# Key-value running sums: per-head diagonal blocks read straight from PSUM, in place of a block mask and a staging tile

A Trainium2 kernel in raw Bass, reviewed for correctness before it was run.

## The reference

~~~python
import numpy as np
import jax
import jax.numpy as jnp
def _softmax(x, axis=-1):
    return jax.nn.softmax(x, axis=axis)
def _gelu(x):
    return jax.nn.gelu(x, approximate=True)
def _silu(x):
    return jax.nn.silu(x)
def _sigmoid(x):
    return jax.nn.sigmoid(x)
def _layernorm(x, axis=-1, eps=1e-05):
    m = jnp.mean(x, axis=axis, keepdims=True)
    v = jnp.var(x, axis=axis, keepdims=True)
    return (x - m) / jnp.sqrt(v + eps)
def _scatter_add(tgt, idx, src, axis=0):
    return tgt.at[idx].add(src)
def _segment_sum(src, seg, n):
    return jax.ops.segment_sum(src, seg, n)
kernel_name = 'mk_vit_tower_d1_tok_img1024_r4_a1b711'
def setup_inputs(seed: int=0):
    np.random.seed(seed)
    _w = jnp.asarray
    def _rec_inputs():
        import jax
        import jax.numpy as jnp
        _rk = jax.random.key(seed)
        x = -0.000125008 + 0.999885 * jax.random.normal(jax.random.fold_in(_rk, 1), (16, 512, 256, 4), jnp.float32)
        return x
    x = _rec_inputs()
    def _L0_tok_setup():
        import jax, jax.numpy as jnp
        import numpy as np
        key = jax.random.key(seed)
        k1, k2, k3 = jax.random.split(key, 3)
        B, H, I, O, Dp1 = (4, 512, 256, 256, 4)
        x = jax.random.normal(k1, (B, H, I, Dp1), dtype=jnp.float32)
        weight = 0.1 * jax.random.normal(k2, (O, Dp1), dtype=jnp.float32)
        weighted_sum = 0.1 * jax.random.normal(k3, (O, I), dtype=jnp.float32)
        return {'x': x, 'weight': weight, 'weighted_sum': weighted_sum}
    _L0_tok_all = _L0_tok_setup()
    _L0_tok_in = {k: v for k, v in _L0_tok_all.items() if k in ('weight', 'weighted_sum')}
    del _L0_tok_all
    def _L0_attn_setup():
        import jax, jax.numpy as jnp
        import numpy as np
        B, S, D, H, DH, FF = (2, 1024, 256, 16, 64, 1024)
        def _ln(x, g, b):
            m = x.mean(-1, keepdims=True)
            v = ((x - m) ** 2).mean(-1, keepdims=True)
            return (x - m) * jax.lax.rsqrt(v + 1e-05) * g + b
        def _phi(x, proj):
            return jax.nn.elu(x @ proj) + 1.0
        key = jax.random.key(seed)
        ks = jax.random.split(key, 10)
        s = 0.02
        return {'x': jax.random.normal(ks[0], (B, S, D), jnp.float32), 'wq': jax.random.normal(ks[1], (D, H * DH), jnp.float32) * s, 'wk': jax.random.normal(ks[2], (D, H * DH), jnp.float32) * s, 'wv': jax.random.normal(ks[3], (D, H * DH), jnp.float32) * s, 'wo': jax.random.normal(ks[4], (H * DH, D), jnp.float32) * s, 'proj': jax.random.normal(ks[5], (DH, DH), jnp.float32) / np.sqrt(DH).astype(np.float32), 'w1': jax.random.normal(ks[6], (D, FF), jnp.float32) * s, 'b1': jnp.zeros((FF,), jnp.float32), 'w2': jax.random.normal(ks[7], (FF, D), jnp.float32) * s, 'b2': jnp.zeros((D,), jnp.float32), 'g1': jnp.ones((D,), jnp.float32), 'beta1': jnp.zeros((D,), jnp.float32), 'g2': jnp.ones((D,), jnp.float32), 'beta2': jnp.zeros((D,), jnp.float32)}
    _L0_attn_all = _L0_attn_setup()
    _L0_attn_in = {k: v for k, v in _L0_attn_all.items() if k in ('wq', 'wk', 'wv', 'wo', 'proj', 'w1', 'b1', 'w2', 'b2', 'g1', 'beta1', 'g2', 'beta2')}
    del _L0_attn_all
    def _L0_ffn_setup():
        import jax, jax.numpy as jnp
        import numpy as np
        B, S, H = (2, 512, 256)
        E_DYN, E_FIX = (8, 1)
        I_DYN, I_FIX = (128, 512)
        TOP_K = 4
        TOP_P = 0.75
        JITTER_EPS = 0.1
        CAPACITY_FACTOR = 1.25
        MIN_CAPACITY = 4
        def _sparse_mixer(scores):
            T = scores.shape[0]
            rows = jnp.arange(T)
            masked_scores = scores
            mults, sels = ([], [])
            for _ in range(TOP_K):
                thr = jnp.max(masked_scores, axis=-1, keepdims=True)
                sel = jnp.argmax(masked_scores, axis=-1)
                factor = jnp.maximum(jnp.abs(scores), jnp.abs(thr))
                jmask = (thr - scores) / factor > 2.0 * JITTER_EPS
                gates = jax.nn.softmax(jnp.where(jmask, -jnp.inf, masked_scores), axis=-1)
                mult = jnp.take_along_axis(gates, sel[:, None], axis=-1)[:, 0]
                masked_scores = masked_scores.at[rows, sel].set(-jnp.inf)
                mults.append(mult)
                sels.append(sel)
            return (jnp.stack(mults, axis=-1), jnp.stack(sels, axis=-1))
        key = jax.random.key(seed)
        k = jax.random.split(key, 8)
        sc = 0.02
        return {'hidden_states': jax.random.normal(k[0], (B, S, H), jnp.float32), 'gate_w': jax.random.normal(k[1], (E_DYN + E_FIX, H), jnp.float32) * sc, 'dyn_gate_w': jax.random.normal(k[2], (E_DYN, I_DYN, H), jnp.float32) * sc, 'dyn_up_w': jax.random.normal(k[3], (E_DYN, I_DYN, H), jnp.float32) * sc, 'dyn_down_w': jax.random.normal(k[4], (E_DYN, H, I_DYN), jnp.float32) * sc, 'sh_gate_w': jax.random.normal(k[5], (E_FIX, I_FIX, H), jnp.float32) * sc, 'sh_up_w': jax.random.normal(k[6], (E_FIX, I_FIX, H), jnp.float32) * sc, 'sh_down_w': jax.random.normal(k[7], (E_FIX, H, I_FIX), jnp.float32) * sc}
    _L0_ffn_all = _L0_ffn_setup()
    _L0_ffn_in = {k: v for k, v in _L0_ffn_all.items() if k in ('gate_w', 'dyn_gate_w', 'dyn_up_w', 'dyn_down_w', 'sh_gate_w', 'sh_up_w', 'sh_down_w')}
    del _L0_ffn_all
    return {'x': x, 'L0_tok_weight': _L0_tok_in['weight'], 'L0_tok_weighted_sum': _L0_tok_in['weighted_sum'], 'L0_attn_wq': _L0_attn_in['wq'], 'L0_attn_wk': _L0_attn_in['wk'], 'L0_attn_wv': _L0_attn_in['wv'], 'L0_attn_wo': _L0_attn_in['wo'], 'L0_attn_proj': _L0_attn_in['proj'], 'L0_attn_w1': _L0_attn_in['w1'], 'L0_attn_b1': _L0_attn_in['b1'], 'L0_attn_w2': _L0_attn_in['w2'], 'L0_attn_b2': _L0_attn_in['b2'], 'L0_attn_g1': _L0_attn_in['g1'], 'L0_attn_beta1': _L0_attn_in['beta1'], 'L0_attn_g2': _L0_attn_in['g2'], 'L0_attn_beta2': _L0_attn_in['beta2'], 'L0_ffn_gate_w': _L0_ffn_in['gate_w'], 'L0_ffn_dyn_gate_w': _L0_ffn_in['dyn_gate_w'], 'L0_ffn_dyn_up_w': _L0_ffn_in['dyn_up_w'], 'L0_ffn_dyn_down_w': _L0_ffn_in['dyn_down_w'], 'L0_ffn_sh_gate_w': _L0_ffn_in['sh_gate_w'], 'L0_ffn_sh_up_w': _L0_ffn_in['sh_up_w'], 'L0_ffn_sh_down_w': _L0_ffn_in['sh_down_w']}
def reference(x, L0_tok_weight, L0_tok_weighted_sum, L0_attn_wq, L0_attn_wk, L0_attn_wv, L0_attn_wo, L0_attn_proj, L0_attn_w1, L0_attn_b1, L0_attn_w2, L0_attn_b2, L0_attn_g1, L0_attn_beta1, L0_attn_g2, L0_attn_beta2, L0_ffn_gate_w, L0_ffn_dyn_gate_w, L0_ffn_dyn_up_w, L0_ffn_dyn_down_w, L0_ffn_sh_gate_w, L0_ffn_sh_up_w, L0_ffn_sh_down_w):
    import jax
    import jax.numpy as jnp
    def _L0_tok_ref(x, weight, weighted_sum):
        import jax, jax.numpy as jnp
        import numpy as np
        return jnp.einsum('bhid,oi,od->bho', x, weighted_sum, weight)
    def _L0_attn_ref(x, wq, wk, wv, wo, proj, w1, b1, w2, b2, g1, beta1, g2, beta2):
        import jax, jax.numpy as jnp
        import numpy as np
        B, S, D, H, DH, FF = (2, 1024, 256, 16, 64, 1024)
        def _ln(x, g, b):
            m = x.mean(-1, keepdims=True)
            v = ((x - m) ** 2).mean(-1, keepdims=True)
            return (x - m) * jax.lax.rsqrt(v + 1e-05) * g + b
        def _phi(x, proj):
            return jax.nn.elu(x @ proj) + 1.0
        b, s, d = x.shape
        h = _ln(x, g1, beta1)
        q = _phi((h @ wq).reshape(b, s, H, DH), proj)
        k = _phi((h @ wk).reshape(b, s, H, DH), proj)
        v = (h @ wv).reshape(b, s, H, DH)
        qs = jnp.moveaxis(q, 1, 0)
        ks_ = jnp.moveaxis(k, 1, 0)
        vs = jnp.moveaxis(v, 1, 0)
        def step(carry, qkv_t):
            kv, ksum = carry
            q_t, k_t, v_t = qkv_t
            kv = kv + k_t[..., :, None] * v_t[..., None, :]
            ksum = ksum + k_t
            num = jnp.einsum('bhd,bhde->bhe', q_t, kv)
            den = jnp.einsum('bhd,bhd->bh', q_t, ksum) + 1e-06
            return ((kv, ksum), num / den[..., None])
        kv0 = jnp.zeros((b, H, DH, DH), x.dtype)
        ks0 = jnp.zeros((b, H, DH), x.dtype)
        _, outs = jax.lax.scan(step, (kv0, ks0), (qs, ks_, vs))
        attn = jnp.moveaxis(outs, 0, 1).reshape(b, s, H * DH) @ wo
        x = x + attn
        h2 = _ln(x, g2, beta2)
        x = x + (jax.nn.gelu(h2 @ w1 + b1, approximate=False) @ w2 + b2)
        return x
    def _L0_ffn_ref(hidden_states, gate_w, dyn_gate_w, dyn_up_w, dyn_down_w, sh_gate_w, sh_up_w, sh_down_w):
        import jax, jax.numpy as jnp
        import numpy as np
        B, S, H = (2, 512, 256)
        E_DYN, E_FIX = (8, 1)
        I_DYN, I_FIX = (128, 512)
        TOP_K = 4
        TOP_P = 0.75
        JITTER_EPS = 0.1
        CAPACITY_FACTOR = 1.25
        MIN_CAPACITY = 4
        def _sparse_mixer(scores):
            T = scores.shape[0]
            rows = jnp.arange(T)
            masked_scores = scores
            mults, sels = ([], [])
            for _ in range(TOP_K):
                thr = jnp.max(masked_scores, axis=-1, keepdims=True)
                sel = jnp.argmax(masked_scores, axis=-1)
                factor = jnp.maximum(jnp.abs(scores), jnp.abs(thr))
                jmask = (thr - scores) / factor > 2.0 * JITTER_EPS
                gates = jax.nn.softmax(jnp.where(jmask, -jnp.inf, masked_scores), axis=-1)
                mult = jnp.take_along_axis(gates, sel[:, None], axis=-1)[:, 0]
                masked_scores = masked_scores.at[rows, sel].set(-jnp.inf)
                mults.append(mult)
                sels.append(sel)
            return (jnp.stack(mults, axis=-1), jnp.stack(sels, axis=-1))
        Bv, Sv, Hv = hidden_states.shape
        T = Bv * Sv
        x = hidden_states.reshape(T, Hv)
        full_logits = x @ gate_w.T
        dyn_logits = full_logits[:, :E_DYN]
        probs = jax.nn.softmax(dyn_logits, axis=-1)
        sorted_p = jnp.sort(probs, axis=-1)[:, ::-1]
        csum = jnp.cumsum(sorted_p, axis=-1)
        dyn_k = jnp.minimum(jnp.sum(csum < TOP_P, axis=-1) + 1, TOP_K)
        mult, sel = _sparse_mixer(dyn_logits)
        slot_valid = jnp.arange(TOP_K)[None, :] < dyn_k[:, None]
        mult = jnp.where(slot_valid, mult, 0.0)
        rows = jnp.arange(T)
        rw = jnp.zeros((T, E_DYN), x.dtype).at[rows[:, None], sel].add(mult)
        rw = rw / jnp.sum(rw, axis=-1, keepdims=True)
        mask_dyn = (rw > 0).astype(jnp.int32)
        cap = max(int(np.ceil(T / E_DYN * CAPACITY_FACTOR)), MIN_CAPACITY)
        mask_dyn = mask_dyn * (jnp.cumsum(mask_dyn, axis=0) <= cap)
        expert_mask = jnp.concatenate([mask_dyn, jnp.ones((T, E_FIX), jnp.int32)], axis=-1)
        maskf = expert_mask.astype(x.dtype)
        gw = jax.nn.softmax(jnp.where(expert_mask == 0, -jnp.inf, full_logits), axis=-1)
        gd = rw * jnp.sum(gw[:, :E_DYN], axis=-1, keepdims=True)
        global_w = jnp.concatenate([gd, gw[:, E_DYN:]], axis=-1) * maskf
        g = jnp.einsum('th,eih->tei', x, dyn_gate_w)
        u = jnp.einsum('th,eih->tei', x, dyn_up_w)
        y_dyn = jnp.einsum('tei,ehi->teh', jax.nn.silu(g) * u, dyn_down_w)
        out = jnp.einsum('te,teh->th', global_w[:, :E_DYN], y_dyn)
        gs = jnp.einsum('th,fih->tfi', x, sh_gate_w)
        us = jnp.einsum('th,fih->tfi', x, sh_up_w)
        y_sh = jnp.einsum('tfi,fhi->tfh', jax.nn.silu(gs) * us, sh_down_w)
        out = out + jnp.einsum('tf,tfh->th', global_w[:, E_DYN:], y_sh)
        return out.reshape(Bv, Sv, Hv)
    h = _L0_tok_ref(x, L0_tok_weight, L0_tok_weighted_sum)
    h = h + _L0_attn_ref(_layernorm(h, axis=-1), L0_attn_wq, L0_attn_wk, L0_attn_wv, L0_attn_wo, L0_attn_proj, L0_attn_w1, L0_attn_b1, L0_attn_w2, L0_attn_b2, L0_attn_g1, L0_attn_beta1, L0_attn_g2, L0_attn_beta2)
    h = h + _L0_ffn_ref(_layernorm(h, axis=-1), L0_ffn_gate_w, L0_ffn_dyn_gate_w, L0_ffn_dyn_up_w, L0_ffn_dyn_down_w, L0_ffn_sh_gate_w, L0_ffn_sh_up_w, L0_ffn_sh_down_w)
    return h
_drawn_inputs = setup_inputs
def setup_inputs(seed=0):
    import zlib
    import numpy as np
    out = dict(_drawn_inputs(seed))
    spreads = {'L0_attn_b1': (0.0, 0.301),
     'L0_attn_b2': (0.0, 0.1),
     'L0_attn_g1': (1.0, 0.6),
     'L0_attn_beta1': (0.0, 0.627),
     'L0_attn_g2': (1.0, 0.6),
     'L0_attn_beta2': (0.0, 0.8)}
    factors = {'L0_attn_wq': 8.0,
     'L0_attn_wk': 8.0,
     'L0_attn_proj': 8.0,
     'L0_ffn_gate_w': 8.0,
     'L0_ffn_dyn_gate_w': 8.0,
     'L0_ffn_dyn_up_w': 8.0,
     'L0_ffn_dyn_down_w': 8.0,
     'L0_ffn_sh_gate_w': 3.915,
     'L0_ffn_sh_up_w': 3.854,
     'L0_ffn_sh_down_w': 3.865}
    for name, (base, spread) in spreads.items():
        noise = np.random.default_rng([zlib.crc32(name.encode()), seed]).standard_normal(out[name].shape)
        drawn = base * np.exp(spread * noise) if base else spread * noise
        out[name] = jnp.asarray(drawn.astype(out[name].dtype))
    for name, factor in factors.items():
        out[name] = (out[name] * factor).astype(out[name].dtype)
    return out
~~~

## The kernel before

This version passed the check below.

Parts that the change does not touch are left out, as marked.

~~~python
import math
from contextlib import ExitStack
import concourse.bass as bass
from concourse import mybir
F32 = mybir.dt.float32
F16 = mybir.dt.float16
U32 = mybir.dt.uint32
ALU = mybir.AluOpType
ACT = mybir.ActivationFunctionType
AX = mybir.AxisListType
P = 128
T = 512
SEQS = 16
D = 256
DT = D // P
XK = 8
HEADS = 16
DH = 64
QT = HEADS * DH // P
VW = DH + 1
CH = 4
EPS = 1e-5
DEN_EPS = 1e-6
HALF = T // 2
XS = XK // 2
FEATS = 8
QK_GROUPS = 2 * QT * DT // 4
VALS = 4
FEAT_ORDER = (0, 4, 1, 5, 2, 6, 3, 7)
DENSE = ((("f", 0),), (("f", 1), ("f", 2)), (("p", 0), ("f", 3)), (("v", 0), ("v", 1)), (("f", 4),),
         (("f", 5), ("f", 6)), (("f", 7), ("v", 2)), (("v", 3),))
LAST_BANK = 1
TURNS = 6 * CH - 2
EXP_LN_SET = 6
EXP_LN_SET = 6
TOK_SCALE = 256.0
V_SCALE = 64.0
WO_SCALE = 64.0
PHI_DOWN = 16.0
QK_SCALE = 1 / PHI_DOWN
# ... lines 41 to 60 left out
def attention_phase(nc, io, w1_w, w2_w, mlp_loaded):
    with ExitStack() as ctx:
        def sb(name, shape, dt=F32):
            return ctx.enter_context(nc.sbuf_tensor(name, [P, *shape], dt))
        def sem(name):
            return ctx.enter_context(nc.semaphore(name))
        tok_h, tok_l = sb("tok_h", [XK, D], F16), sb("tok_l", [XK, D], F16)
        qk_h, qk_l = sb("qk_h", [DT, 2 * QT * P], F16), sb("qk_l", [DT, 2 * QT * P], F16)
        wv_h, wv_l = sb("wv_h", [DT, HEADS * DH], F16), sb("wv_l", [DT, HEADS * DH], F16)
        wo_h, wo_l = sb("wo_h", [QT, D], F16), sb("wo_l", [QT, D], F16)
        ones = sb("ones", [P])
        ident = sb("ident", [P], F16)
        mask = sb("mask", [P])
        block_mask = sb("block_mask", [2, 2, VW])
        g1 = sb("g1", [DT])
        b1 = sb("b1", [DT])
        blank = sb("blank", [ROW], U32)
        slots_cleared = sem("slots_cleared")
        with ExitStack() as pre:
            def tmp(name, shape, dt=F32):
                return pre.enter_context(nc.sbuf_tensor(name, [P, *shape], dt))
            ws = tmp("ws", [DT, D])
            wd = tmp("wd", [4, D])
            tok_w = tmp("tok_w", [2, D])
            wqkT = tmp("wqkT", [2 * QT, D])
            proj2 = tmp("proj2", [P])
            qk_w = tmp("qk_w", [2, P])
            wv_w = tmp("wv_w", [DT, HEADS * DH])
            wo_w = tmp("wo_w", [QT, D])
            ps = [pre.enter_context(nc.psum_tensor(f"pre_ps{i}", [P, 512], F32)) for i in range(2)]
            loaded = pre.enter_context(nc.semaphore("w_loaded"))
            made = pre.enter_context(nc.semaphore("const_made"))
            zeroed = pre.enter_context(nc.semaphore("proj_zeroed"))
            tok_mul = pre.enter_context(nc.semaphore("tok_mul"))
            tok_hi = pre.enter_context(nc.semaphore("tok_hi"))
            tok_lo = pre.enter_context(nc.semaphore("tok_lo"))
            qk_mm = pre.enter_context(nc.semaphore("qk_mm"))
            qk_hi = pre.enter_context(nc.semaphore("qk_hi"))
            qk_lo = pre.enter_context(nc.semaphore("qk_lo"))
            vo_hi = pre.enter_context(nc.semaphore("vo_hi"))
            proj_loaded = pre.enter_context(nc.semaphore("proj_loaded"))
            def qk_cols(n):
                return slice(n // DT * 4 * P, (n // DT + 1) * 4 * P)
            with nc.Block() as block:
                @block.sync
                def _(sp):
# ... lines 107 to 110 left out
                    sp.dma_start(g1[:, :], io["g1"]).then_inc(loaded, 16)
                    sp.dma_start(b1[:, :], io["beta1"]).then_inc(loaded, 16)
                    sp.wait_ge(zeroed, 1)
                    sp.dma_start(proj2[0:DH, 0:DH], io["proj"]).then_inc(proj_loaded, 16)
                    sp.dma_start(proj2[DH:P, DH:P], io["proj"]).then_inc(proj_loaded, 16)
                    sp.wait_ge(loaded, 96)
                    sp.wait_ge(proj_loaded, 64)
                @block.gpsimd
                def _(gp):
                    gp.memset(ones[:, :], 1.0 / D).then_inc(made, 1)
                    identity(nc, gp, ident[:, :], made, 1)
                    causal_mask(nc, gp, mask[:, :], made, 3)
                    gp.memset(block_mask[:, :, :, :], 0.0).then_inc(made, 1)
                    gp.wait_ge(made, 6)
                    gp.memset(block_mask[0:DH, :, 0, :], 1.0).then_inc(made, 1)
                    gp.memset(block_mask[DH:P, :, 1, :], 1.0).then_inc(made, 1)
                    gp.wait_ge(made, 8)
                    gp.memset(blank[:, :], 0).then_inc(made, 1)
                    gp.wait_ge(made, 9)
                    gp.iota(blank[:, ROW_ID:ROW_ID + 1], [[0, 1]], base=TOKENS, channel_multiplier=1)
                @block.tensor
                def _(pe):
                    pe.wait_ge(proj_loaded, 64)
                    for n in range(QK_GROUPS):
                        m, first = n % DT, n // DT * 4
                        if n >= 2:
                            pe.wait_ge(qk_lo, n - 1)
                        for k in range(4):
                            mm = pe.matmul(ps[n % 2][:, k * P:(k + 1) * P], wqkT[:, first + k, m * P:(m + 1) * P],
                                           proj2[:, :], start=True, stop=True, skip_group_check=True)
                        mm.then_inc(qk_mm, 1)
# ... lines 142 to 182 left out
        xc = sb("xc", [DT, HALF])
        sq = sb("sq", [DT, HALF])
        lnt = sb("lnt", [HALF])
        r0 = sb("r0", [HALF])
        r1 = sb("r1", [HALF])
        x0 = sb("x0", [DT, HALF])
        tn = sb("tn", [DT, HALF])
        nh, nl = sb("nh", [DT, T], F16), sb("nl", [DT, T], F16)
        ez, rz, fz = sb("ez", [2, 2, HALF]), sb("rz", [2, 2, HALF]), sb("fz", [2, 2, HALF])
        qkh, qkl = sb("qkh", [2 * QT, T], F16), sb("qkl", [2 * QT, T], F16)
        vh, vl = sb("vh", [CH, HEADS, VW], F16), sb("vl", [CH, HEADS, VW], F16)
        kt = sb("kt", [2, QT, P], F16)
        kvt = sb("kvt", [2, 2, VW])
        kvacc = sb("kvacc", [QT, 2, VW])
        kvh, kvl = sb("kvh", [QT, 2, VW], F16), sb("kvl", [QT, 2, VW], F16)
        sm = sb("sm", [2, 4, P])
        sh, sl = sb("sh", [4, 4, P], F16), sb("sl", [4, 4, P], F16)
        dn, rd = sb("dn", [2, 4]), sb("rd", [2, 4])
        on = sb("on", [2, 4, DH])
        oh, ol = sb("oh", [2, 4 * DH], F16), sb("ol", [2, 4 * DH], F16)
        ot = sb("ot", [2, QT, T], F16)
        at = sb("at", [DT, HALF])
        def bank(name, dt=F32):
            return ctx.enter_context(nc.psum_tensor(name, [P, 2048 // (4 if dt == F32 else 2)], dt))
        pM = bank("pM")
# ... lines 208 to 215 left out
            sem("h_ready"), sem("mean_done"), sem("xc_ready"), sem("sq_ready"), sem("var_done"))
        rs_step = sem("rs_step")
        x0_ready, tn_ready, nh_ready, nl_ready = sem("x0_ready"), sem("tn_ready"), sem("nh_ready"), sem("nl_ready")
        h_stored, x0_stored = sem("h_stored"), sem("x0_stored")
        qk_done, e_ready, z_read, f_ready, fh_ready, fl_ready = (
            sem("qk_done"), sem("e_ready"), sem("z_read"), sem("f_ready"), sem("fh_ready"), sem("fl_ready"))
        v_done, vh_ready, vl_ready, v_ones = sem("v_done"), sem("vh_ready"), sem("vl_ready"), sem("v_ones")
        s_done, sm_ready, sh_ready = sem("s_done"), sem("sm_ready"), sem("sh_ready")
        sl_ready = [sem("sl_even"), sem("sl_odd")]
        o_done, dn_ready, rd_ready, on_ready, oh_ready, ol_ready = (
            sem("o_done"), sem("dn_ready"), sem("rd_ready"), sem("on_ready"), sem("oh_ready"), sem("ol_ready"))
        turned, turn_read = sem("turned"), sem("turn_read")
        kv_done, kvt_ready, kva_ready, kvh_ready, kvl_ready = (
            sem("kv_done"), sem("kvt_ready"), sem("kva_ready"), sem("kvh_ready"), sem("kvl_ready"))
        at_done, at_ready, at_stored = sem("at_done"), sem("at_ready"), sem("at_stored")
        NKV = 4 * (CH - 1)
        UNITS = 2 * SEQS
        def quad_heads(q):
            return [8 * (q // 2) + q % 2 + 2 * k for k in range(4)]
        def score_place(h):
            return 2 * (h // 8) + h % 2, (h % 8) // 2
        def key_turn(i, c, part):
            return count(i, TURNS, 6 * c + 2 * part + 1)
        def output_turn(i, c, g):
            return count(i, TURNS, 6 * c + (2, 4, 5, 6)[g] if c < CH - 1 else 6 * c + g + 1)
        def run(engine, steps):
# ... lines 242 to 370 left out
        def _(sp):
            def load(u, k):
# ... lines 373 to 375 left out
                sp.dma_start(xs[:, k, :, :].rearrange("p a n -> p (a n)"),
                             io["x"].rearrange("(s h) k p n -> s h k p n", h=2)[u[0], u[1], k]).then_inc(x_loaded[k], 16)
            def rows(name, u):
                return io[name][u[0], :, :, u[1] * HALF:(u[1] + 1) * HALF].rearrange("t p n -> p t n")
            def store_h(u):
                sp.wait_ge(h_ready, units(u, 1, 1))
                sp.dma_start(rows("h_dram", u), hT[:, :, :]).then_inc(h_stored, 16)
            def store_x0(u):
                sp.wait_ge(x0_ready, units(u, 1, 1))
                sp.dma_start(rows("x0_dram", u), x0[:, :, :]).then_inc(x0_stored, 16)
            def store_attention(u):
                sp.wait_ge(at_ready, units(u, 1, 1))
                sp.dma_start(rows("at_dram", u), at[:, :, :]).then_inc(at_stored, 16)
            def clear_slots(e):
                rows = io["slot_dram"][e * SLOTS:(e + 1) * SLOTS, :].rearrange("(p n) w -> p n w", p=P)
                sp.dma_start(rows, blank[:, :].unsqueeze(1).broadcast_to([P, TILES, ROW])).then_inc(slots_cleared, 16)
            def unit(u, start=False):
                if u[1] == 1 and u[0] < EXPERTS:
# ... lines 394 to 429 left out
        def _(pe):
# ... lines 431 to 434 left out
            def half(u):
                return slice(u[1] * HALF, (u[1] + 1) * HALF)
            def mix(u, k):
                if k == 0 and some(units(u, 5, -4)):
# ... lines 439 to 441 left out
                for t in range(2):
                    for m in range(DT):
                        cols = slice(m * P, (m + 1) * P)
                        mm = three(pM[:, m * HALF:(m + 1) * HALF], tok_h[:, 2 * k + t, cols], tok_l[:, 2 * k + t, cols],
                                   xh[:, k, t, :], xl[:, k, t, :], k == t == m == 0, k == XS - 1 and t == 1)
# ... lines 447 to 465 left out
            def features(w, n, bank_no, before):
# ... lines 467 to 470 left out
                for b in range(2):
                    j = 2 * FEAT_ORDER[n] + b
                    cols = slice(j * P, (j + 1) * P)
                    for t in range(DT):
                        mm = three(pF[bank_no][:, b * HALF:(b + 1) * HALF], qk_h[:, t, cols], qk_l[:, t, cols],
                                   nh[:, t, half(w)], nl[:, t, half(w)], b == t == 0, t == DT - 1)
                mm.then_inc(qk_done, 1)
            def values(w, n, bank_no, before):
                bank_free(w, before)
                c = 2 * w[1] + n // 2
                toks, cols = slice(c * P, (c + 1) * P), slice(n % 2 * T, (n % 2 + 1) * T)
                for t in range(DT):
                    mm = three(pF[bank_no][:, :], nh[:, t, toks], nl[:, t, toks], wv_h[:, t, cols], wv_l[:, t, cols],
                               t == 0, t == DT - 1)
                mm.then_inc(v_done, 1)
            def project(u, bank_no, before):
                bank_free(after(u, 2 - before[2] * (before[0] == "p")), before)
                pe.wait_ge(turn_read, output_turn(u[0], 2 * u[1] + 1, 3))
                for m in range(DT):
                    cols = slice(m * P, (m + 1) * P)
                    for t in range(QT):
                        mm = three(pF[bank_no][:, m * HALF:(m + 1) * HALF], wo_h[:, t, cols], wo_l[:, t, cols],
                                   ot[:, 0, t, half(u)], ot[:, 1, t, half(u)], m == t == 0, t == QT - 1)
                mm.then_inc(at_done, 1)
            def scores(i, c, q):
                toks = slice(c * P, (c + 1) * P)
                pe.wait_ge(fl_ready, units((i, c // 2), FEATS, 4 if q < 2 else FEATS))
                n = 4 * c + q
                if some(count(i, 16, n)):
                    pe.wait_ge(sm_ready, count(i, 16, n))
                for k, h in enumerate(quad_heads(q)):
                    rows = slice(DH * (h % 2), DH * (h % 2) + DH)
                    key, qry = QT + h // 2, h // 2
                    mm = three(pS[:, k * P:(k + 1) * P], qkh[rows, key, toks], qkl[rows, key, toks],
                               qkh[rows, qry, toks], qkl[rows, qry, toks], k == 0, True)
                mm.then_inc(s_done, 1)
            def keys(i, c, part):
                toks = slice(c * P, (c + 1) * P)
                if part == 1:
                    pe.wait_ge(fl_ready, units((i, c // 2), FEATS, FEATS))
# ... lines 511 to 517 left out
            def outputs(i, c, g):
                n = 4 * c + g
                toks = slice(c * P, (c + 1) * P)
                out = pO[g % 2]
                if some(count(i, 16, n - 1)):
                    pe.wait_ge(on_ready, count(i, 16, n - 1))
                first = True
                if c > 0:
                    pe.wait_ge(kvh_ready, count(i, NKV, 4 * (c - 1) + g + 1))
                    pe.wait_ge(kvl_ready, count(i, NKV, 4 * (c - 1) + g + 1))
                    for k in range(2):
                        p = 2 * g + k
                        mm = three(out[:, 2 * VW * k:2 * VW * (k + 1)], qkh[:, p, toks], qkl[:, p, toks],
                                   kvh[:, p, :, :], kvl[:, p, :, :], first, True)
                        first = False
# ... lines 533 to 540 left out
                    pe.wait_ge(vl_ready, count(i, 2 * VALS, 2 * c + 2))
                for k in range(4):
                    h = 4 * g + k
                    q, w = score_place(h)
                    mm = three(out[:, VW * k:VW * (k + 1)], sh[:, q, w, :], sl[:, q, w, :],
                               vh[:, c, h, :], vl[:, c, h, :], first, True)
                    first = False
                mm.then_inc(o_done, 1)
            def sums(i, c, g):
                u = 4 * c + g
                pe.wait_ge(turn_read, key_turn(i, c, g // 2))
                if some(count(i, NKV, u)):
                    pe.wait_ge(kvt_ready, count(i, NKV, u))
                for k in range(2):
                    p = 2 * g + k
                    mm = three(pKV[:, 2 * VW * k:2 * VW * (k + 1)], kt[:, 0, p, :], kt[:, 1, p, :],
                               vh[:, c, 2 * p:2 * p + 2, :], vl[:, c, 2 * p:2 * p + 2, :], k == 0, True)
                mm.then_inc(kv_done, 1)
            def turn(i, c, g):
                n = 4 * c + g
                if some(output_turn(i, c, g) - 1):
                    pe.wait_ge(turn_read, output_turn(i, c, g) - 1)
                pe.wait_ge(oh_ready, count(i, 16, n + 1))
                pe.wait_ge(ol_ready, count(i, 16, n + 1))
                for part, src in enumerate((oh, ol)):
# ... lines 566 to 572 left out
        def _(act):
# ... lines 574 to 621 left out
            def values(w, n, bank_no, before):
                c, eight = 2 * w[1] + n // 2, n % 2
                act.wait_ge(v_done, units(w, VALS, n + 1))
                nc.scalar.activation(vh[:, c, 8 * eight:8 * eight + 8, 0:DH],
                                     pF[bank_no][:, :].rearrange("p (h e) -> p h e", e=DH), ACT.Copy,
                                     scale=1 / V_SCALE).then_inc(vh_ready, 1)
            def scores_split(i, c, q):
# ... lines 629 to 644 left out
                if g >= 2:
                    last = output_turn(i, c, g - 2)
                elif c > 0:
                    last = output_turn(i, c - 1, g + 2)
                else:
                    last = count(i, TURNS, g - 1)
                if some(last):
                    act.wait_ge(turned, last)
                nc.scalar.activation(oh[:, n % 2, :], on[:, n % 2, :, :].rearrange("p a b -> p (a b)"),
                                     ACT.Copy).then_inc(oh_ready, 1)
            def sums_split(i, c, g):
                u = 4 * c + g
                act.wait_ge(kva_ready, count(i, NKV, u + 1))
                act.wait_ge(o_done, count(i, 16, u + 1))
                nc.scalar.activation(kvh[:, 2 * g:2 * g + 2, :, :], kvacc[:, 2 * g:2 * g + 2, :, :],
                                     ACT.Copy).then_inc(kvh_ready, 1)
            run(act, dict(split=split, h=h, centre=centre, rstd=rstd, normed=normed, features=features, values=values,
                          scores_split=scores_split, turn=turn, outputs_split=outputs_split,
                          sums_split=sums_split))
        @block.vector
        def _(ve):
            def centre(u):
                ve.wait_ge(mean_done, units(u, 1, 1))
                if some(units(u, 1, 0)):
                    ve.wait_ge(sq_ready, units(u, 1, 0))
# ... lines 670 to 681 left out
            def normed(u):
# ... lines 683 to 690 left out
                for m in range(DT):
                    cols = slice(u[1] * HALF, (u[1] + 1) * HALF)
                    ve.wait_ge(tn_ready, units(u, DT, m + 1))
                    ve.wait_ge(nh_ready, units(u, DT, m + 1))
                    nc.vector.scalar_tensor_tensor(nl[:, m, cols], tn[:, m, :], b1[:, m:m + 1], nh[:, m, cols],
                                                   ALU.add, ALU.subtract).then_inc(nl_ready, 1)
            def phi(w, n, bank_no):
                s = n % 2
# ... lines 699 to 702 left out
                nc.vector.scalar_tensor_tensor(fz[:, s, :, :], pF[bank_no][:, :].rearrange("p (b n) -> p b n", b=2), 0.0,
                                               ez[:, s, :, :], ALU.max, ALU.add).then_inc(f_ready, 1)
                ve.wait_ge(f_ready, units(w, FEATS, n + 1))
                nc.vector.tensor_copy(qkh[:, pair:pair + 2, w[1] * HALF:(w[1] + 1) * HALF],
                                      fz[:, s, :, :]).then_inc(fh_ready, 1)
            def values(w, n, bank_no, before):
                c, heads = 2 * w[1] + n // 2, slice(n % 2 * 8, n % 2 * 8 + 8)
                ve.wait_ge(vh_ready, units(w, VALS, n + 1))
                nc.vector.scalar_tensor_tensor(vl[:, c, heads, 0:DH], pF[bank_no][:, :].rearrange("p (h e) -> p h e", e=DH),
                                               1 / V_SCALE, vh[:, c, heads, 0:DH],
                                               ALU.mult, ALU.subtract).then_inc(vl_ready, 1)
            def project_read(u, bank_no):
# ... lines 715 to 733 left out
            def keys(i, c, part):
                ve.wait_ge(turned, key_turn(i, c, part))
                if some(count(i, NKV, 4 * c - 2 + 2 * part)):
                    ve.wait_ge(kv_done, count(i, NKV, 4 * c - 2 + 2 * part))
                nc.vector.tensor_copy(kt[:, :, 4 * part:4 * part + 4, :],
                                      pT[:, :].rearrange("p (a f n) -> p a f n", a=2, f=4)).then_inc(turn_read, 1)
            def outputs(i, c, g):
                n = 4 * c + g
                s = n % 2
                heads = pO[g % 2][:, 0:4 * VW].rearrange("p (h e) -> p h e", e=VW)
                ve.wait_ge(o_done, count(i, 16, n + 1))
                nc.vector.tensor_scalar(dn[:, s, :], heads[:, :, DH], DEN_EPS / PHI_DOWN ** 2, None,
                                        ALU.add).then_inc(dn_ready, 1)
                ve.wait_ge(dn_ready, count(i, 16, n + 1))
                nc.vector.reciprocal(rd[:, s, :], dn[:, s, :]).then_inc(rd_ready, 1)
                ve.wait_ge(rd_ready, count(i, 16, n + 1))
                if some(count(i, 16, n - 1)):
                    ve.wait_ge(oh_ready, count(i, 16, n - 1))
                    ve.wait_ge(ol_ready, count(i, 16, n - 1))
                nc.vector.tensor_tensor(on[:, s, :, :], heads[:, :, 0:DH],
                                        rd[:, s, :].unsqueeze(2).broadcast_to([P, 4, DH]),
                                        ALU.mult).then_inc(on_ready, 1)
            def sums(i, c, g):
                u = 4 * c + g
                ve.wait_ge(kv_done, count(i, NKV, u + 1))
                pairs = slice(2 * g, 2 * g + 2)
                found = pKV[:, 0:4 * VW].rearrange("p (a b e) -> p a b e", a=2, b=2)
                if c == 0:
                    if some(count(i, NKV, 0)):
                        ve.wait_ge(kvh_ready, count(i, NKV, 0))
                        ve.wait_ge(kvl_ready, count(i, NKV, 0))
                    nc.vector.tensor_tensor(kvt[:, :, :, :], found, block_mask[:, :, :, :],
                                            ALU.mult).then_inc(kvt_ready, 1)
                    ve.wait_ge(kvt_ready, count(i, NKV, u + 1))
                    nc.vector.tensor_copy(kvacc[:, pairs, :, :], kvt[:, :, :, :]).then_inc(kva_ready, 1)
                else:
                    ve.wait_ge(kva_ready, count(i, NKV, u))
                    nc.vector.tensor_tensor(kvt[:, :, :, :], found, block_mask[:, :, :, :],
                                            ALU.mult).then_inc(kvt_ready, 1)
                    ve.wait_ge(kvt_ready, count(i, NKV, u + 1))
                    ve.wait_ge(kvh_ready, count(i, NKV, u - 3))
                    ve.wait_ge(kvl_ready, count(i, NKV, u - 3))
                    nc.vector.tensor_tensor(kvacc[:, pairs, :, :], kvacc[:, pairs, :, :], kvt[:, :, :, :],
                                            ALU.add).then_inc(kva_ready, 1)
            run(ve, dict(centre=centre, x0=x0_rows, normed=normed, phi=phi, values=values, project_read=project_read,
                         scores=scores, scores_split=scores_split, keys=keys, outputs=outputs, sums=sums))
        @block.gpsimd
        def _(gp):
            gp.memset(vh[:, :, :, DH:VW], 1.0).then_inc(v_ones, 1)
            gp.memset(vl[:, :, :, DH:VW], 0.0).then_inc(v_ones, 1)
            def split(u, k):
                gp.wait_ge(xh_ready, units(u, XS, k + 1))
                if some(units(u, XS, k + 1 - XS)):
                    gp.wait_ge(tok_done, units(u, XS, k + 1 - XS))
                nc.gpsimd.tensor_tensor(xl[:, k, :, :], xs[:, k, :, :], xh[:, k, :, :], ALU.subtract).then_inc(xl_ready, 1)
            def phi(w, n, bank_no):
                pair = 2 * FEAT_ORDER[n]
                cols = slice(w[1] * HALF, (w[1] + 1) * HALF)
                gp.wait_ge(fh_ready, units(w, FEATS, n + 1))
                nc.gpsimd.tensor_tensor(qkl[:, pair:pair + 2, cols], fz[:, n % 2, :, :], qkh[:, pair:pair + 2, cols],
                                        ALU.subtract).then_inc(fl_ready, 1)
            def scores_split(i, c, q):
                if q % 2 == 0:
# ... lines 797 to 804 left out
            def sums_split(i, c, g):
                u = 4 * c + g
                gp.wait_ge(kvh_ready, count(i, NKV, u + 1))
                pairs = slice(2 * g, 2 * g + 2)
                nc.gpsimd.tensor_tensor(kvl[:, pairs, :, :], kvacc[:, pairs, :, :], kvh[:, pairs, :, :],
                                        ALU.subtract).then_inc(kvl_ready, 1)
            run(gp, dict(split=split, phi=phi, scores_split=scores_split, outputs_split=outputs_split,
                         sums_split=sums_split))
FT = 8
EXPERTS = 8
SLOTS = 1280
TILES = SLOTS // P
TOP = 4
ST = 4
TOKENS = SEQS * T
DUMMIES = P
W1_SCALE = 64.0
W2_SCALE = 64.0
GATE_SCALE = 8.0
SH_SCALE = 16.0
SHD_SCALE = 16.0
FAR = 1.0e6
ROW_ID = D
ROW_W = D + 1
ROW = 272
def mlp_phase(nc, io, w1_w, w2_w, mlp_loaded):
    with ExitStack() as ctx:
        def sb(name, shape, dt=F32):
            return ctx.enter_context(nc.sbuf_tensor(name, [P, *shape], dt))
        def sem(name):
            return ctx.enter_context(nc.semaphore(name))
# ... lines 836 to 860 left out
        with ExitStack() as pre:
            def tmp(name, shape, dt=F32):
                return pre.enter_context(nc.sbuf_tensor(name, [P, *shape], dt))
            sg_w, sd_w = tmp("sg_w", [DT, 2 * ST * P]), tmp("sd_w", [ST, D])
            gw_w = tmp("gw_w", [DT, EXPERTS + 1])
            loaded = pre.enter_context(nc.semaphore("w2_loaded"))
            split_loaded = [mlp_loaded, mlp_loaded, *(pre.enter_context(nc.semaphore(n)) for n in (
                "sg_loaded", "sd_loaded", "gw_loaded"))]
            hi_ready = pre.enter_context(nc.semaphore("w2_hi"))
            made = pre.enter_context(nc.semaphore("made2"))
            filled = pre.enter_context(nc.semaphore("filled"))
            cleared = pre.enter_context(nc.semaphore("cleared"))
# ... lines 873 to 947 left out
        def bank(name):
            return ctx.enter_context(nc.psum_tensor(name, [P, 512], F32))
# ... lines 950 to 1021 left out
        def _(sp):
# ... lines 1023 to 1026 left out
            def store_out(i):
                rows = io["out"][0:TOKENS, :].rearrange("(s c p) n -> s p c n", c=CH, p=P)
                sp.wait_ge(ob_ready, count(i, CH, CH))
                sp.dma_start(rows[i], ob[:, :, :]).then_inc(ob_stored, 16)
            load(1)
            load(2)
# ... lines 1033 to 1042 left out
        def _(pe):
# ... lines 1044 to 1061 left out
            def w1(i, before, js):
# ... lines 1063 to 1065 left out
                for j in js:
                    if j >= 2:
                        pe.wait_ge(gz_ready, count(i, FT, j - 1))
                    elif not (type(i) is int and i < 2):
                        pe.wait_ge(az_ready, count(i, ST, -ST))
                    cols = slice(j * P, (j + 1) * P)
                    for t in range(DT):
                        mm = three(pW[j % 2][:, :], w1_h[:, t, cols], w1_l[:, t, cols], n2h[:, t, :], n2l[:, t, :],
                                   t == 0, t == DT - 1)
                    mm.then_inc(w1_done, 1)
            def w2(i, js):
                if js[0] == 0 and not (type(i) is int and i < 2):
                    pe.wait_ge(ob_ready, count(i, CH, -CH))
                for j in js:
                    pe.wait_ge(gh_ready, count(i, FT, j + 1))
                    pe.wait_ge(gl_odd if j % 2 else gl_even, count(i, FT // 2, j // 2 + 1))
                    for m in range(DT):
                        cols = slice(m * P, (m + 1) * P)
                        mm = three(pY[m][:, :], w2_h[:, j, cols], w2_l[:, j, cols], gh[:, j, :], gl[:, j, :],
                                   j == 0, j == FT - 1)
# ... lines 1086 to 1094 left out
            def gate_up(i, after, js):
                for j in js:
# ... lines 1097 to 1109 left out
                    for out, base in ((g, 0), (u, ST * P)):
                        cols = slice(base + j * P, base + (j + 1) * P)
                        for t in range(DT):
                            mm = three(out[:, :], sg_h[:, t, cols], sg_l[:, t, cols], xnh[:, t, :], xnl[:, t, :],
# ... lines 1114 to 1121 left out
            def down(i):
                pe.wait_ge(hp_ready, DT * SEQS if type(i) is int and i == SEQS - 1 else count(i + 1, DT, DT))
                for k in range(ST):
                    pe.wait_ge(ah_ready, count(i, ST, k + 1))
                    pe.wait_ge(al_ready, count(i, ST, k + 1))
                    for c in range(CH):
                        toks = slice(c * P, (c + 1) * P)
                        mm = three(pY[c % 2][:, c // 2 * D:(c // 2 + 1) * D], ah[:, k, toks], al[:, k, toks],
                                   sd_h[:, k, :], sd_l[:, k, :], k == 0 and c < 2, k == ST - 1)
                mm.then_inc(down_done, 1)
            def logits(i):
# ... lines 1133 to 1136 left out
                for c in range(CH):
                    toks = slice(c * P, (c + 1) * P)
                    for t in range(DT):
                        mm = three(pL[:, c * n:(c + 1) * n], xnh[:, t, toks], xnl[:, t, toks], gw_h[:, t, :],
                                   gw_l[:, t, :], c == 0 and t == 0, t == DT - 1)
                mm.then_inc(lg_done, 1)
            def turn_rows(i, before):
                pe.wait_ge(xnh_ready, count(i, DT, DT))
                pe.wait_ge(xnl_ready, count(i, DT, DT))
                for half in range(2):
# ... lines 1147 to 1153 left out
                    for c in range(2):
                        toks = slice((2 * half + c) * P, (2 * half + c + 1) * P)
                        for part, src in enumerate((xnh, xnl)):
                            for t in range(DT):
# ... lines 1158 to 1160 left out
            def turn_sums(i):
                for half in range(2):
                    pe.wait_ge(xt_ready, count(i, 2, half + 1))
                    for c in range(2):
                        toks = slice((2 * half + c) * P, (2 * half + c + 1) * P)
                        for t in range(DT):
                            w = c * DT + t
# ... lines 1168 to 1277 left out
        def _(ve):
# ... lines 1279 to 1294 left out
            def shift2(i):
                for m in range(DT):
                    ve.wait_ge(tn2_ready, count(i, DT, m + 1))
                    ve.wait_ge(n2h_ready, count(i, DT, m + 1))
                    nc.vector.scalar_tensor_tensor(n2l[:, m, :], tn2[:, m, :], vecs[:, 1, m:m + 1], n2h[:, m, :],
                                                   ALU.add, ALU.subtract).then_inc(n2l_ready, 1)
            def w1(i, before, js):
                if js[0] == 0 and not at_start(i):
# ... lines 1303 to 1311 left out
            def w2(i, js):
# ... lines 1313 to 1318 left out
                for m in range(DT):
                    nc.vector.scalar_tensor_tensor(hp[:, m, :], pY[m][:, :], 1 / W2_SCALE, hx[:, m, :],
                                                   ALU.mult, ALU.add).then_inc(hp_ready, 1)
            def mean3(i, before):
                ve.wait_ge(mean3_done, count(i, 1, 1))
# ... lines 1324 to 1353 left out
            def down(i):
# ... lines 1355 to 1359 left out
                for c in range(CH):
                    nc.vector.scalar_tensor_tensor(ob[:, c, :], pY[c % 2][:, c // 2 * D:(c // 2 + 1) * D], w8[:, c:c + 1], ht[:, c, :],
                                                   ALU.mult, ALU.add).then_inc(ob_ready, 1)
            def flat(t):
                return t[:, :, :].rearrange("p c e -> p (c e)")
            def routing(i, lo, hi):
                E = EXPERTS
# ... lines 1367 to 1375 left out
                V = nc.vector
# ... lines 1377 to 1392 left out
                link(lambda: V.tensor_tensor(cube(before), other, mine, ALU.is_gt))
                link(lambda: V.tensor_tensor(before[:, :, :], before[:, :, :], scr[:, :, :], ALU.add))
                link(lambda: V.tensor_reduce(flat(rank), before[:, :, :], AX.X, ALU.add))
                link(lambda: V.scalar_tensor_tensor(mu[:, :, :], lg[:, :, 0:E], -1.0, lg[:, :, 0:E], ALU.mult, ALU.max))
# ... lines 1397 to 1464 left out
                if hi == ROUTE_STEPS:
                    if i >= 1:
                        ve.wait_ge(rows_sent, count(i, 16 * CH * TOP, 0))
                    V.scalar_tensor_tensor(slot_u[:, :, :], slot_f[:, :, :], -1.0, far[:, :, :],
                                           ALU.add, ALU.add).then_inc(routed, 1)
                assert state[0] == ROUTE_STEPS, state
            def logits(i):
# ... lines 1472 to 1482 left out
        def _(gp):
            def rows(i):
                gp.wait_ge(x0_in, count(i, 16, 16))
                gp.wait_ge(at_in, count(i, 16, 16))
# ... lines 1487 to 1490 left out
                for m in range(DT):
                    nc.gpsimd.tensor_tensor(x1[:, m, :], x0b[:, m, :], atb[:, m, :], ALU.add).then_inc(x1_ready, 1)
            def w1(i, before, js):
                for j in (j for j in js if j % 2 == 0):
# ... lines 1495 to 1498 left out
            def sums(i):
# ... lines 1500 to 1503 left out
                for m in range(DT):
                    nc.gpsimd.tensor_tensor(hx[:, m, :], hb[:, m, :], x1[:, m, :], ALU.add).then_inc(hx_ready, 1)
            def gate_up(i, after, js):
                for j in js:
# ... lines 1508 to 1559 left out
ROUTE_STEPS = 51
EXP1_AFTER = 2
MASK_AFTER = 28
EXP2_AFTER = 36
ROUTE_CUTS = (43, 46, 49, ROUTE_STEPS)
DYN_SCALE = 8.0
WCOLS = 2 * DT * P + D
GROUPS = TILES // 2
PG = 2 * GROUPS
PT = 2 * TILES
RING = 6
def routed_phase(nc, io):
    with ExitStack() as ctx:
        def sb(name, shape, dt=F32):
            return ctx.enter_context(nc.sbuf_tensor(name, [P, *shape], dt))
        def sem(name):
            return ctx.enter_context(nc.semaphore(name))
        def bank(name):
            return ctx.enter_context(nc.psum_tensor(name, [P, 512], F32))
# ... lines 1579 to 1598 left out
        ALL = EXPERTS * GROUPS
# ... lines 1600 to 1603 left out
        def _(sp):
            def rows(g):
                e, part = g // GROUPS, g % GROUPS
                if g >= RING:
# ... lines 1608 to 1738 left out
        def _(gp):
            identity(nc, gp, ident[:, :], made, 0)
            for n in range(2 * ALL):
# ... lines 1742 to 1746 left out
                nc.gpsimd.indirect_dma_start(io["out"], bass.IndirectOffsetOnAxis(xg[:, n // 2 % RING, n % 2, ROW_ID:ROW_ID + 1], 0),
                                             yb[:, n % 4, :], None, compute_op=ALU.add).then_inc(added[n % 4], 16)
            for n in range(2 * ALL - 4, 2 * ALL):
                landed(gp, n)
def build(nc, io):
    io["slot_dram"] = nc.dram_tensor("slot_dram", [EXPERTS * SLOTS, ROW], U32, kind="Internal").ap()
    with ExitStack() as ctx:
        w1_w = ctx.enter_context(nc.sbuf_tensor("w1_w", [P, DT, FT * P], F32))
        w2_w = ctx.enter_context(nc.sbuf_tensor("w2_w", [P, FT, D], F32))
        mlp_loaded = ctx.enter_context(nc.semaphore("mlp_loaded"))
# ... lines 1757 to 1759 left out
def kernel(**inputs):
# ... lines 1761 to 1798 left out
    for name, v in arrays.items():
        launch[f"in_{name}"] = v
        io[name] = nc.dram_tensor(f"in_{name}", list(v.shape), mybir.dt.from_np(v.dtype), kind="ExternalInput").ap()
    io["out"] = nc.dram_tensor("out_rows", [TOKENS + DUMMIES, D], F32, kind="ExternalOutput").ap()
    for name in ("h_dram", "x0_dram", "at_dram"):
        io[name] = nc.dram_tensor(name, [SEQS, DT, P, T], F32, kind="Internal").ap()
    io["xrow_dram"] = nc.dram_tensor("xrow_dram", [TOKENS + DUMMIES, 2 * D], F16, kind="Internal").ap()
    io["list_dram"] = nc.dram_tensor("list_dram", [EXPERTS * SLOTS, 2], U32, kind="Internal").ap()
# ... lines 1807 to 1810 left out
~~~

## The change

Each key-value matmul yields a 128 by 130 block per head pair, of which only the two 64-row diagonal blocks are wanted. The change drops `block_mask` and the staging tile `kvt`. VectorE now copies (first chunk) or adds (later chunks) each diagonal block from `pKV` into `kvacc`, and the off-diagonal blocks stay at a zero that GpSimd writes once at the start. `kva_ready` then rises by two per unit, and it also serves to release `pKV`.

~~~diff
--- before.py
+++ after.py
@@ -70,9 +70,8 @@
         wo_h, wo_l = sb("wo_h", [QT, D], F16), sb("wo_l", [QT, D], F16)
         ones = sb("ones", [P])
         ident = sb("ident", [P], F16)
         mask = sb("mask", [P])
-        block_mask = sb("block_mask", [2, 2, VW])
         g1 = sb("g1", [DT])
         b1 = sb("b1", [DT])
         blank = sb("blank", [ROW], U32)
         slots_cleared = sem("slots_cleared")
@@ -119,15 +118,10 @@
                 def _(gp):
                     gp.memset(ones[:, :], 1.0 / D).then_inc(made, 1)
                     identity(nc, gp, ident[:, :], made, 1)
                     causal_mask(nc, gp, mask[:, :], made, 3)
-                    gp.memset(block_mask[:, :, :, :], 0.0).then_inc(made, 1)
+                    gp.memset(blank[:, :], 0).then_inc(made, 1)
                     gp.wait_ge(made, 6)
-                    gp.memset(block_mask[0:DH, :, 0, :], 1.0).then_inc(made, 1)
-                    gp.memset(block_mask[DH:P, :, 1, :], 1.0).then_inc(made, 1)
-                    gp.wait_ge(made, 8)
-                    gp.memset(blank[:, :], 0).then_inc(made, 1)
-                    gp.wait_ge(made, 9)
                     gp.iota(blank[:, ROW_ID:ROW_ID + 1], [[0, 1]], base=TOKENS, channel_multiplier=1)
                 @block.tensor
                 def _(pe):
                     pe.wait_ge(proj_loaded, 64)
@@ -191,9 +185,8 @@
         ez, rz, fz = sb("ez", [2, 2, HALF]), sb("rz", [2, 2, HALF]), sb("fz", [2, 2, HALF])
         qkh, qkl = sb("qkh", [2 * QT, T], F16), sb("qkl", [2 * QT, T], F16)
         vh, vl = sb("vh", [CH, HEADS, VW], F16), sb("vl", [CH, HEADS, VW], F16)
         kt = sb("kt", [2, QT, P], F16)
-        kvt = sb("kvt", [2, 2, VW])
         kvacc = sb("kvacc", [QT, 2, VW])
         kvh, kvl = sb("kvh", [QT, 2, VW], F16), sb("kvl", [QT, 2, VW], F16)
         sm = sb("sm", [2, 4, P])
         sh, sl = sb("sh", [4, 4, P], F16), sb("sl", [4, 4, P], F16)
@@ -224,10 +217,10 @@
         sl_ready = [sem("sl_even"), sem("sl_odd")]
         o_done, dn_ready, rd_ready, on_ready, oh_ready, ol_ready = (
             sem("o_done"), sem("dn_ready"), sem("rd_ready"), sem("on_ready"), sem("oh_ready"), sem("ol_ready"))
         turned, turn_read = sem("turned"), sem("turn_read")
-        kv_done, kvt_ready, kva_ready, kvh_ready, kvl_ready = (
-            sem("kv_done"), sem("kvt_ready"), sem("kva_ready"), sem("kvh_ready"), sem("kvl_ready"))
+        kv_done, kva_zeroed, kva_ready, kvh_ready, kvl_ready = (
+            sem("kv_done"), sem("kva_zeroed"), sem("kva_ready"), sem("kvh_ready"), sem("kvl_ready"))
         at_done, at_ready, at_stored = sem("at_done"), sem("at_ready"), sem("at_stored")
         NKV = 4 * (CH - 1)
         UNITS = 2 * SEQS
         def quad_heads(q):
@@ -549,9 +542,9 @@
             def sums(i, c, g):
                 u = 4 * c + g
                 pe.wait_ge(turn_read, key_turn(i, c, g // 2))
                 if some(count(i, NKV, u)):
-                    pe.wait_ge(kvt_ready, count(i, NKV, u))
+                    pe.wait_ge(kva_ready, count(i, 2 * NKV, 2 * u))
                 for k in range(2):
                     p = 2 * g + k
                     mm = three(pKV[:, 2 * VW * k:2 * VW * (k + 1)], kt[:, 0, p, :], kt[:, 1, p, :],
                                vh[:, c, 2 * p:2 * p + 2, :], vl[:, c, 2 * p:2 * p + 2, :], k == 0, True)
@@ -653,9 +646,9 @@
                 nc.scalar.activation(oh[:, n % 2, :], on[:, n % 2, :, :].rearrange("p a b -> p (a b)"),
                                      ACT.Copy).then_inc(oh_ready, 1)
             def sums_split(i, c, g):
                 u = 4 * c + g
-                act.wait_ge(kva_ready, count(i, NKV, u + 1))
+                act.wait_ge(kva_ready, count(i, 2 * NKV, 2 * (u + 1)))
                 act.wait_ge(o_done, count(i, 16, u + 1))
                 nc.scalar.activation(kvh[:, 2 * g:2 * g + 2, :, :], kvacc[:, 2 * g:2 * g + 2, :, :],
                                      ACT.Copy).then_inc(kvh_ready, 1)
             run(act, dict(split=split, h=h, centre=centre, rstd=rstd, normed=normed, features=features, values=values,
@@ -758,30 +751,31 @@
                 ve.wait_ge(kv_done, count(i, NKV, u + 1))
                 pairs = slice(2 * g, 2 * g + 2)
                 found = pKV[:, 0:4 * VW].rearrange("p (a b e) -> p a b e", a=2, b=2)
                 if c == 0:
+                    if i == 0 and g == 0:
+                        ve.wait_ge(kva_zeroed, 1)
                     if some(count(i, NKV, 0)):
                         ve.wait_ge(kvh_ready, count(i, NKV, 0))
                         ve.wait_ge(kvl_ready, count(i, NKV, 0))
-                    nc.vector.tensor_tensor(kvt[:, :, :, :], found, block_mask[:, :, :, :],
-                                            ALU.mult).then_inc(kvt_ready, 1)
-                    ve.wait_ge(kvt_ready, count(i, NKV, u + 1))
-                    nc.vector.tensor_copy(kvacc[:, pairs, :, :], kvt[:, :, :, :]).then_inc(kva_ready, 1)
+                    for b in range(2):
+                        rows = slice(b * DH, (b + 1) * DH)
+                        nc.vector.tensor_copy(kvacc[rows, pairs, b, :], found[rows, :, b, :]).then_inc(kva_ready, 1)
                 else:
-                    ve.wait_ge(kva_ready, count(i, NKV, u))
-                    nc.vector.tensor_tensor(kvt[:, :, :, :], found, block_mask[:, :, :, :],
-                                            ALU.mult).then_inc(kvt_ready, 1)
-                    ve.wait_ge(kvt_ready, count(i, NKV, u + 1))
+                    ve.wait_ge(kva_ready, count(i, 2 * NKV, 2 * (u - 3)))
                     ve.wait_ge(kvh_ready, count(i, NKV, u - 3))
                     ve.wait_ge(kvl_ready, count(i, NKV, u - 3))
-                    nc.vector.tensor_tensor(kvacc[:, pairs, :, :], kvacc[:, pairs, :, :], kvt[:, :, :, :],
-                                            ALU.add).then_inc(kva_ready, 1)
+                    for b in range(2):
+                        rows = slice(b * DH, (b + 1) * DH)
+                        nc.vector.tensor_tensor(kvacc[rows, pairs, b, :], kvacc[rows, pairs, b, :], found[rows, :, b, :],
+                                                ALU.add).then_inc(kva_ready, 1)
             run(ve, dict(centre=centre, x0=x0_rows, normed=normed, phi=phi, values=values, project_read=project_read,
                          scores=scores, scores_split=scores_split, keys=keys, outputs=outputs, sums=sums))
         @block.gpsimd
         def _(gp):
             gp.memset(vh[:, :, :, DH:VW], 1.0).then_inc(v_ones, 1)
             gp.memset(vl[:, :, :, DH:VW], 0.0).then_inc(v_ones, 1)
+            gp.memset(kvacc[:, :, :, :], 0.0).then_inc(kva_zeroed, 1)
             def split(u, k):
                 gp.wait_ge(xh_ready, units(u, XS, k + 1))
                 if some(units(u, XS, k + 1 - XS)):
                     gp.wait_ge(tok_done, units(u, XS, k + 1 - XS))
~~~

## The check

The check is the build for the chip, then a run in the instruction-level simulator with its race detector on. The run must end, and the outputs must be finite and agree with the reference within bounds. The ways it can end:

A. it passes
B. a data race: two accesses to the same memory (SBUF, PSUM or DRAM) that nothing orders, a PSUM bank conflict among them
C. a semaphore race: a wait that different increments can meet, or an increment or clear that is not ordered with a wait and can change what the wait sees
D. deadlock or hang: instructions wait on each other for ever, whether the build finds the cycle, the simulator stops, or the run times out
E. NaN or inf turns up in an output or on the way
F. wrong values: finite, but they differ from the reference by more than the check allows
G. a read of memory that was never written or still holds another tile's data, or an access out of bounds
H. the build refuses the kernel: no space, an operand or instruction that the hardware rules do not allow, or a check of the builder such as low-precision accumulation
I. the chip stops the program with an error

## The review, before the run

**Release of `pKV`.** PE writes it in `sums` and VectorE reads it in two instructions. VectorE waits on `kv_done` at u+1 first. PE now waits on `kva_ready` at `count(i, 2 * NKV, 2 * u)`. Each unit gives two increments, both from VectorE's in-order stream. With NKV = 12, a sequence adds 24. For i=1, u=0 the wait is 24, which is every read of sequence 0. For i=0, u=5 it is 10, which is units 0 to 4 in full. No half-read bank can be overwritten, and PE and VectorE do not meet in that bank.

**`kvacc`, write after write and read after write.** For c > 0 the last writer of the same `pairs` is unit u-4. Its second increment brings the count to 2(u-3), which is exactly `count(i, 2 * NKV, 2 * (u - 3))`. The older, stronger wait at u protected `kvt`, which is gone.

**`kvacc`, write after read.** ACT and GpSimd read it in `sums_split`. The waits on `kvh_ready` and `kvl_ready` at u-3 cover unit u-4. At c == 0 the waits at `count(i, NKV, 0)` cover the whole previous sequence. ACT's own wait is `2 * (u + 1)`, so it needs both halves.

**The one-off zero.** `gp.memset(kvacc[:, :, :, :], 0.0).then_inc(kva_zeroed, 1)` precedes all GpSimd steps. VectorE waits on it before its first write at i = 0, c = 0, g = 0, and later units follow in program order. ACT reads the off-diagonal zeros behind `kva_ready`, so the memset is ordered before it through VectorE. GpSimd's read follows `kvh_ready`, on the same chain. The memset sits in the second block, beside the existing `vh` and `vl` memsets, behind the same block boundary.

**Off-diagonal blocks later on.** Only `kvacc[rows, pairs, b, :]` is ever written, with rows 0–63 for b = 0 and rows 64–127 for b = 1. These are the blocks where the removed mask held 1.0. The others stay zero through all 16 sequences, so `kvh` and `kvl` get the same zeros as before.

**Shapes and operand rules.** `found[rows, :, b, :]` and `kvacc[rows, pairs, b, :]` are both [64, 2, 65] fp32. Starts are partition 0 or 64 and equal for all operands. The add has one PSUM input, within the limit on the Trainium skill's PSUM page. It also has only one SBUF input, so the two-quadrant hazard for VectorE does not arise. The add is in place over an identical pattern. All 260 columns of `pKV` are written by the two matmul groups.

**`made` counts.** The old wait at 6 after the mask memset shows that five increments precede it. The `blank` memset is now the sixth, so `gp.wait_ge(made, 6)` orders it before the `iota`. No shown line waits for 8 or 9 any more.

**Deadlock.** This is the real change of timing. PE's `sums(u)` used to need only the first VectorE operation of unit u-1. It now needs the whole of it, and thus `kvh_ready` and `kvl_ready` at u-4, which is the split of unit u-5. That split needs `o_done` for output u-5, in chunk c-1 or earlier. The turn numbering puts `keys(c, 0)` at 6c+1, after the last output turn of chunk c-1 at 6c, so PE has issued those outputs before `sums(c, ·)`. No cycle appears. VectorE was already blocked on the same conditions.

**Least trusted place.** `if i == 0 and g == 0` depends on `i` being a Python integer for the first sequence, and `run` is not shown. The plain tests `u[0] < EXPERTS` and `if i >= 1` elsewhere in the passing version point to unrolled integers. An extra wait in later trips would be harmless. A hidden use of `kvt_ready` or of the old `kva_ready` scale is the other remaining risk.

**Numerics.** The values equal the old masked ones: copy or add of the same fp32 numbers in the same order.

Chances: A 0.91, B 0.025, C 0.01, D 0.02, E 0.005, F 0.01, G 0.005, H 0.01, I 0.005.

Forecast: A

## The result

The version passed the check. It also gave the right result on a Trainium2 chip.

## Why

The change holds because every shown wait on `kva_ready` counts the two increments that each unit now gives, and because the blocks that are no longer written are zeroed once.

**Release of `pKV`.** VectorE now reads the bank in two instructions per unit. Each ends in `.then_inc(kva_ready, 1)`, and both sit in one in-order stream. PE waits with `pe.wait_ge(kva_ready, count(i, 2 * NKV, 2 * u))`. In the first sequence, unit 1 waits for 2, so both halves of unit 0 have been read. At i=1, u=0 the value is 24, which is all twelve units of sequence 0. Had the old `count(i, NKV, u)` been kept on `kva_ready`, unit 1 would have waited for 1. That count alone would not have kept PE from writing the bank while VectorE still read its second half (not run).

**ACT's read of `kvacc`.** `act.wait_ge(kva_ready, count(i, 2 * NKV, 2 * (u + 1)))` needs both halves, for instance 2 for unit 0. A wait left at u+1 would have let the fp16 split start with rows 64–127 not yet written (not run).

**Accumulation.** Unit u adds to what unit u-4 left. `ve.wait_ge(kva_ready, count(i, 2 * NKV, 2 * (u - 3)))` is exactly unit u-4's second increment. The order has a second support: `kvh_ready` at u-3 implies that ACT had already met the same count before it read. The waits on `kvh_ready` and `kvl_ready` also keep the in-place add behind both readers of the old value.

**Off-diagonal zeros.** The output matmul takes `qkh[:, p, toks]` against `kvh[:, p, :, :]` over all 128 partitions. Both blocks of each row therefore matter, and the unwanted one must be zero. `gp.memset(kvacc[:, :, :, :], 0.0).then_inc(kva_zeroed, 1)` supplies the zeros. The later copies and adds touch only `kvacc[rows, pairs, b, :]` on the diagonal, so the zeros survive every sequence. Without the memset, ACT would have read bytes of `kvacc` that nothing in this phase had written (not run).

**Order of the memset.** `ve.wait_ge(kva_zeroed, 1)` stands before VectorE's first write. Another path probably exists: later GpSimd instructions raise `fl_ready`, and PE waits for it in `scores` and, when `part == 1`, in `keys`. If PE's step order, which is not shown, puts such a wait before unit 0's `keys`, it leads through `turned`, `turn_read` and `kv_done` to VectorE. That path relies on a later GpSimd instruction's completion covering the memset. Whether the check would accept it alone was not run.

**The `made` counter.** The `blank` memset takes the place of the mask memset as the sixth increment, so `gp.wait_ge(made, 6)` now orders it before the `iota`. A wait left at 9, with three increments removed, would have had nothing shown to meet it (not run).

**Progress.** PE's `sums` for unit u now needs all of unit u-1 on VectorE, hence the split of unit u-5 and output u-5. In the turn numbering, `key_turn(i, c, 0)` is 6c+1. The last output turn of chunk c-1 is 6c, and it needs that chunk's outputs. Those outputs therefore come before `sums` of chunk c, and no cycle closes.

**Operands.** Each add takes one input from PSUM and one from SBUF, and both start at partition 0 or both at 64. The Trainium skill's PSUM page allows a VectorE instruction one PSUM tensor input.

The evidence does not settle which of the doubly covered waits could be dropped. Nor does it show whether the change saves time.

## On a chip

The check counts a PSUM bank conflict as a data race and found none in `pKV`, though a simulator pass does not measure real timing. By the Trainium skill's PSUM page, the chip does not stall two engines that touch one bank and quadrant at once: the run finishes with an error status, and colliding reads mostly return wrong data. The code orders the two with VectorE's wait on `kv_done` and PE's wait on `kva_ready`, and the Trainium2 run gave the right result.

## The review in hindsight

The forecast of A was right. The deciding step was the count under "Release of `pKV`": two increments per unit, 24 per sequence, and PE's wait set to twice the unit number. The same doubling was then checked at ACT's wait and at VectorE's own.

One argument was weak. The review took `i` for a Python integer because "The plain tests `u[0] < EXPERTS` and `if i >= 1` elsewhere in the passing version point to unrolled integers". Other visible lines, in `mlp_phase`, point the other way: `type(i) is int and i < 2` and `type(i) is int and i == SEQS - 1` suggest that an index there may be something else. `if i == 0 and g == 0` needs the first sequence to come with a plain 0. The pass fits that.

For the order of writes and reads in the accumulation, the review named the `2 * (u - 3)` wait and did not note that the wait on `kvh_ready` at u-3 already implies it.

## What to carry to other kernels

When one instruction becomes two and both raise the same semaphore, list every waiter on that semaphore and recompute its number, including the per-sequence stride. Work out the first two units and the first unit of the second sequence by hand. When a mask is replaced by writing only the wanted blocks, find who zeroes the rest, what orders that before the first reader, and whether any later write touches it. When a semaphore also takes over the release of a bank, check that the count its waiter asks for is reached only after the last read.
